# A change to a kernel

A Trainium2 kernel in raw Bass. Each change is traced through the code before it is run; then its result is given, and at the end why.

## The inputs

From the reference program:

~~~python
kernel_name = 'mk_seq_preln_d1_jaxref_r8_1acb8f'
_drawn_inputs = setup_inputs
def setup_inputs(seed: int=0):
    np.random.seed(seed)
    _w = jnp.asarray
    def _L0_attn_setup():
        import math
        import jax, jax.numpy as jnp
        import numpy as np
        NUM_HEADS = 32
        HIDDEN = 512
        HEAD_DIM = HIDDEN // NUM_HEADS
        NEG_INF = -1e+30
        def _alibi_slopes(n: int) -> jnp.ndarray:
            cp2 = 2 ** math.floor(math.log2(n))
            base = 2.0 ** (-2.0 ** (-(math.log2(cp2) - 3)))
            slopes = base ** np.arange(1, cp2 + 1, dtype=np.float64)
            if cp2 != n:
                extra_base = 2.0 ** (-2.0 ** (-(math.log2(2 * cp2) - 3)))
                rem = min(cp2, n - cp2)
                extra = extra_base ** np.arange(1, 1 + 2 * rem, 2, dtype=np.float64)
                slopes = np.concatenate([slopes, extra])
            return jnp.asarray(slopes, dtype=jnp.float32)
        key = jax.random.key(seed)
        k1, k2, k3 = jax.random.split(key, 3)
        B, S = (2, 256)
        hidden_states = jax.random.normal(k1, (B, S, HIDDEN), dtype=jnp.float32)
        Wqkv = jax.random.normal(k2, (HIDDEN, NUM_HEADS * HEAD_DIM + 2 * HEAD_DIM), dtype=jnp.float32) * 0.02
        Wo = jax.random.normal(k3, (HIDDEN, HIDDEN), dtype=jnp.float32) * 0.02
        return {'hidden_states': hidden_states, 'Wqkv': Wqkv, 'Wo': Wo}
    _L0_attn_in = _L0_attn_setup()
    def _L0_ffn_setup():
        import jax, jax.numpy as jnp
        import numpy as np
        BATCH, TOK, DIM, OUT = (4, 256, 512, 512)
        E, R, TOP_K = (8, 16, 2)
        SCALING = 16.0 / R
        key = jax.random.key(seed)
        ks = jax.random.split(key, 6)
        return {'x': jax.random.normal(ks[0], (BATCH, TOK, DIM), dtype=jnp.float32), 'W_base': jax.random.normal(ks[1], (OUT, DIM), dtype=jnp.float32) / np.sqrt(DIM), 'b_base': jax.random.normal(ks[2], (OUT,), dtype=jnp.float32) * 0.01, 'W_gate': jax.random.normal(ks[3], (E, DIM), dtype=jnp.float32) * 0.01, 'A': jax.random.normal(ks[4], (E, R, DIM), dtype=jnp.float32) / np.sqrt(DIM), 'B': jax.random.normal(ks[5], (OUT, OUT // OUT * R * 0 + R), dtype=jnp.float32)[None].repeat(E, 0) * 0.0 + jax.random.normal(ks[5], (E, OUT, R), dtype=jnp.float32) * 0.02}
    _L0_ffn_in = _L0_ffn_setup()
    _d = {'L0_attn_hidden_states': _L0_attn_in['hidden_states'], 'L0_attn_Wqkv': _L0_attn_in['Wqkv'], 'L0_attn_Wo': _L0_attn_in['Wo'], 'L0_ffn_W_base': _L0_ffn_in['W_base'], 'L0_ffn_b_base': _L0_ffn_in['b_base'], 'L0_ffn_W_gate': _L0_ffn_in['W_gate'], 'L0_ffn_A': _L0_ffn_in['A'], 'L0_ffn_B': _L0_ffn_in['B']}
    _x0 = _d['L0_attn_hidden_states']
    _d['L0_attn_hidden_states'] = jax.random.normal(jax.random.fold_in(jax.random.key(seed), 1), (2, 1024, 512), dtype=_x0.dtype)
    del _x0
    return _d
def setup_inputs(seed=0):
    import zlib
    import numpy as np
    out = dict(_drawn_inputs(seed))
    spreads = {}
    factors = {'L0_ffn_b_base': 8.0}
    for name, (base, spread) in spreads.items():
        noise = np.random.default_rng([zlib.crc32(name.encode()), seed]).standard_normal(out[name].shape)
        drawn = base * np.exp(spread * noise) if base else spread * noise
        out[name] = jnp.asarray(drawn.astype(out[name].dtype))
    for name, factor in factors.items():
        out[name] = (out[name] * factor).astype(out[name].dtype)
    return out
~~~

## The kernel

This version passes the check below. Parts that the changes do not touch are left out, as marked.

~~~python
from contextlib import ExitStack
import concourse.bass as bass
from concourse import mybir
F32 = mybir.dt.float32
BF16 = mybir.dt.bfloat16
U32 = mybir.dt.uint32
ALU = mybir.AluOpType
ACT = mybir.ActivationFunctionType
AX_X = mybir.AxisListType.X
P = 128
B, S, D = 2, 1024, 512
H, DH = 32, 16
E, R = 8, 16
KC = D // P
CH = 512
QT = CH // P
NCH = B * S // CH
UH = 4
PAIRS = H // UH // 2
NB = 2 * PAIRS
NK = B * NB
NU = 2 * NK
# ... lines 23 to 26 left out
ROWS = ROW_MAX + 3
N_STAIR = P // DH - 1
STAIR_ROWS = ROWS + N_STAIR
# ... lines 30 to 32 left out
TURN_AFTER = 3
LAG = 2
XW = E * R + E
NT = B * S // P
LINKS_PER_TILE = 16
class Chain:
    def __init__(self, eng, sem):
        self.eng, self.sem, self.n, self.i, self.per = eng, sem, 0, None, 0
    def link(self, ins, plain_next=False):
        ins.then_inc(self.sem, 1)
        self.n += 1
        self.eng.wait_ge(self.sem, self.n if self.i is None else self.n + self.i * self.per)
        if plain_next:
            self.eng.nop(nofuse=True)
    def enter(self, i, per):
        self.i, self.per, self.first = i, per, self.n
# ... lines 49 to 70 stand in the diff
SC0 = [sum(HALVES[:n]) for n in range(NTI + 1)]
NSC = SC0[NTI]
def pe_order(k):
    work = []
    for n, (late, t, off) in enumerate(TILES):
        w = CH - off
        if 1 <= k <= NK:
            work.append((UH // HALVES[n] * w, ("scores", k - 1, (n, 0))))
        m, v = (k - 1, n - LAG) if n >= LAG else (k - 2, n - LAG + NTI)
        if 0 <= m < NK:
            work.append((UH * (CH - TILES[v][2]), ("values", m, v)))
        if 1 <= k <= NK and HALVES[n] == 2:
# ... lines 83 to 112 stand in the diff
        def sem(name):
            return ctx.enter_context(nc.semaphore(name))
        q_dram = nc.dram_tensor("q_dram", (NCH, 3, D, CH), BF16, kind="Internal").ap()
        m_dram = nc.dram_tensor("m_dram", (NU, 3, UH * QT, P), BF16, kind="Internal").ap()
        o_dram = nc.dram_tensor("o_dram", (NU, P, CH), F32, kind="Internal").ap()
        sum_dram = nc.dram_tensor("sum_dram", (NU, UH, CH), F32, kind="Internal").ap()
        rcp_dram = nc.dram_tensor("rcp_dram", (NU, UH, CH), F32, kind="Internal").ap()
        AR = PAIRS * CH
        arena = sb("arena", [P, 2 * AR * 2 + H * CH])
        q_op = arena[:, 4 * AR:4 * AR + H * CH].bitcast(BF16)
        q_op_pairs = q_op[:, :].rearrange("p (l g n) -> p l g n", g=PAIRS, l=2)
        def heads_of(c):
            return arena[:, c * 2 * AR:c * 2 * AR + AR].rearrange("p (g q) -> p g q", g=PAIRS)
# ... lines 126 to 143 left out
        lora_sb = sb("lora_sb", [P, D])
        bias_sb = sb("bias_sb", [P, D])
        ident = sb("ident", [P, P])
        future = sb("future", [P, CH])
        kmask = sb("kmask", [P, 3])
        iota = sb("iota", [P, E])
# ... lines 150 to 153 left out
        stats = sb("stats", [P, QT, 6])
        mv = sb("mv", [P, QT, 2])
        ve = sb("ve", [P, QT])
        lnv = sb("lnv", [P, QT])
# ... lines 158 to 166 stand in the diff
        xn2T = x_sb[:, 1, 2:4].rearrange("p r (k q) -> p r k q", k=KC)
        old_w = wqkv_sb[:, :, :].rearrange("p k n -> p (k n)")
        att = old_w[:, 0:2 * D].rearrange("p (r g q) -> p r g q", r=2, g=PAIRS)
        y_sb = old_w[:, 2 * D:4 * D].rearrange("p (r d) -> p r d", r=2)
        ff = sb("ff", [P, 2, 64])
        idx8 = sb("idx8", [P, 2, 8], U32)
        hw = sb("hw", [P, 2, E * R])
        hwT = sb("hwT", [P, 2, P])
        psum = ctx.enter_context(nc.psum_tensor("psum", [P, 8, 512], F32))
        ident_in_sem = sem("ident_in_sem")
        w_in = sem("w_in")
        c_in = sem("c_in")
# ... lines 179 to 193 left out
        vt_full = sem("vt_full")
        v_ready = sem("v_ready")
        k_ready = sem("k_ready")
        dve_chain = sem("dve_chain")
# ... lines 198 to 204 stand in the diff
        m_loaded = sem("m_loaded")
        s_full = sem("s_full")
        exp_done = sem("exp_done")
        diag_done = sem("diag_done")
        pv_done = sem("pv_done")
# ... lines 210 to 214 left out
        heads_in = [sem(f"heads_in{c}") for c in range(NCH)]
        x2_in = [sem(f"x2_in{c}") for c in range(NCH)]
# ... lines 217 to 231 left out
        hwT_ready = sem("hwT_ready")
        z_full = sem("z_full")
        y_ready = sem("y_ready")
        out_sem = [sem("out_sem0"), sem("out_sem1")]
# ... lines 236 to 247 stand in the diff
                sp.dma_start(x_sb[:, 0, t], x_rows[0][:, t]).then_inc(x0_in[t], 16)
            for k in range(KC):
# ... lines 250 to 255 stand in the diff
            for a in range(2):
                sp.dma_start(q_op[ROWS:STAIR_ROWS, a * H * CH:(a + 1) * H * CH], stair_in).then_inc(c_in, 16)
            sp.dma_start(iota[:], iota_in).then_inc(c_in, 16)
# ... lines 259 to 261 left out
            def load_queries(c):
                sp.wait_ge(q_loaded, 16 * 6 * c)
                sp.wait_ge(q_stored, 16 * 4 * (c + 1))
                for n, (a, _) in enumerate(PARTS):
                    sp.dma_start(q_op_pairs[DH * n:DH * (n + 1), c % 2].rearrange("d g (h q) -> d (g h) q", q=CH),
                                 q_dram[c, a].rearrange("(h d) q -> d h q", d=DH)).then_inc(q_loaded, 16)
            def load_pair(g, i=None):
# ... lines 269 to 273 left out
                for late in range(2):
                    for n, (a, _) in enumerate(PARTS):
                        sp.dma_start(q_op_pairs[DH * n:DH * (n + 1), late, bass.ds(gi, 1)].rearrange("d g (h q) -> d (g h) q", q=CH),
                                     q_dram[NCH // 2 + late, a, bass.ds(gi * P, P)].rearrange("(h d) q -> d h q", d=DH)
# ... lines 278 to 280 left out
            def store_unit(u, i=None):
                uu = at_loop(u, i, 4)
# ... lines 283 to 287 left out
                sp.dma_start(o_dram[bass.ds(uu, 1)].rearrange("u p q -> (u p) q"), o_sb[:, u % 2]).then_inc(o_stored, 16)
                ones = DH * (1 - (u // 2) % 2)
                sp.dma_start(sum_dram[bass.ds(uu, 1)].rearrange("u j q -> (u j) q"),
# ... lines 291 to 299 stand in the diff
                    sp.wait_ge(m_loaded, at_loop(16 * u, i, 64))
                    plain_next()
                sp.dma_start(q_op[ROW_MAX:ROWS, bass.ds(unit_col(u, 0, i), UH * CH)],
                             m_dram[bass.ds(uu, 1)].rearrange("u a n q -> (u a) (n q)")).then_inc(m_loaded, 16)
            def load_sums(b):
                sp.wait_ge(o_stored, 32 * 2 * NB * (b + 1))
                if b:
                    sp.wait_ge(rcp_stored, 16 * b)
                sp.dma_start(sums[:], sum_dram[2 * NB * b:2 * NB * (b + 1)].rearrange("u j (s q) -> (u j s) q", s=2)
                             ).then_inc(sums_in, 16)
            def store_rcps(b):
                sp.wait_ge(rcp_ready, b + 1)
                sp.dma_start(rcp_dram[2 * NB * b:2 * NB * (b + 1)].rearrange("u j (s q) -> (u j s) q", s=2), sums[:]
                             ).then_inc(rcp_stored, 16)
            def load_heads(c):
# ... lines 315 to 322 stand in the diff
                        sp.dma_start(heads_of(c)[p0:p0 + DH], o_c[s, p0:p0 + DH]).then_inc(heads_in[c], 16)
                        sp.dma_start(rcps_of(c)[p0:p0 + DH],
                                     r_c[s, j:j + 1].broadcast_to((DH, PAIRS, CH))).then_inc(heads_in[c], 16)
# ... lines 326 to 337 stand in the diff
            sp.dma_start(wb_sb[:], wb.rearrange("(k p) n -> p k n", p=P)).then_inc(w2_in, 16)
            sp.dma_start(ag_sb[:], ag.rearrange("(k p) n -> p k n", p=P)).then_inc(w2_in, 16)
            sp.dma_start(lora_sb[:], lora).then_inc(w2_in, 16)
            sp.dma_start(bias_sb[:], bias).then_inc(w2_in, 16)
            step(0)
            sp.wait_ge(k_ready, NCH)
            sp.wait_ge(v_ready, NCH)
            sp.dma_start(x2_of(0), x_rows[0]).then_inc(x2_in[0], 16)
            step(1)
            with sp.Fori(0, PAIRS - 1) as i:
# ... lines 348 to 350 left out
            step(NB)
# ... lines 352 to 364 left out
            sp.wait_ge(pv_done, NTI * NK)
# ... lines 366 to 371 left out
            with sp.Fori(0, NT // 2) as i:
                for s in range(2):
                    sp.wait_ge(y_ready, i * 2 + s + 1)
                    plain_next()
                    sp.dma_start(out_rows[bass.ds(i * 2 + s, 1)].rearrange("n p d -> (n p) d"), y_sb[:, s]).then_inc(out_sem[s], 16)
# ... lines 377 to 379 left out
        def _(pe):
            def transposes(c, tiles=range(QT)):
                for t in tiles:
# ... lines 383 to 386 left out
                    for k in range(KC):
                        last = nc.tensor.transpose(psum[:, NSB + n % 2, k * P:(k + 1) * P],
                                                   x_sb[:, c % 2, t, k * P:(k + 1) * P], ident[:])
                    last.then_inc(turned, 1)
# ... lines 391 to 399 left out
            def project(c, m, slots):
                if m == 0:
                    pe.wait_ge(xnT_ready, QT * (c + 1))
                width = P if m < 4 else 112
                bank = ring_bank(c, m)
                for k in range(KC):
                    last = nc.tensor.matmul(bank[0:width], wqkv_sb[:, k, P * m:P * m + width], xnT[:, c % 2, k, :],
                                            start=(k == 0), stop=(k == KC - 1))
                    if k == KC - 1:
                        last.then_inc(proj_full, 1)
                    for r in slots[len(slots) * k // KC:len(slots) * (k + 1) // KC]:
                        max_slot(0, r, None)
            def values(c):
                bank = ring_bank(c, 5)
                pe.wait_ge(proj_free, 5 * c + 5)
                for t in range(QT):
# ... lines 416 to 432 stand in the diff
                    pe.wait_ge(q_loaded, 16 * 6 * 2)
                b = k // NB
# ... lines 435 to 441 stand in the diff
                last.then_inc(slot_full, 1)
            def scores(m, at, i):
                n, hp = at
# ... lines 445 to 457 stand in the diff
                    if diag:
                        last = nc.tensor.matmul(at[:, 0:P], k_op[0:STAIR_ROWS, b, t * P:(t + 1) * P],
                                                q_op[0:STAIR_ROWS, bass.ds(col, P)], start=True, stop=True)
                    if diag < w:
                        last = nc.tensor.matmul(at[:, diag:w], k_op[0:ROWS, b, t * P:(t + 1) * P],
                                                q_op[0:ROWS, bass.ds(col + diag, w - diag)], start=True, stop=True)
# ... lines 464 to 477 stand in the diff
                                            probs[:, n % 4, j, 0:CH - off], start=(t == 0), stop=(t == last_tile))
                last.then_inc(pv_done, 1)
            def step(k, i=None):
                for what, m, n in pe_order(k):
                    if k == 1 and what == "scores" and n == (0, 1):
                        values(NCH - 1)
                    if k == NK and what == "scores" and n in OUT_AMONG:
                        tile, g = divmod(OUT_AMONG.index(n), PAIRS)
                        out_proj(tile, None, (g,))
                    if k == NK and what == "scores" and n == (TURN_AT, 0):
                        turn_xn2(0, None)
# ... lines 489 to 495 stand in the diff
                for g in some:
                    last = nc.tensor.matmul(psum[:, n % 2], att[:, n % 2, g, :], wo_sb[:, g, :], start=(g == 0), stop=(g == PAIRS - 1))
                if g == PAIRS - 1:
                    last.then_inc(y_full, 1)
            def turn_xn2(n, i):
# ... lines 501 to 503 left out
                for k in range(KC):
                    last = nc.tensor.transpose(psum[:, 2 + n % 2, k * P:(k + 1) * P], xn2[:, n % 2, k * P:(k + 1) * P], ident[:])
                last.then_inc(turned2, 1)
            def base_and_lora_in(n, i):
# ... lines 508 to 510 left out
                for k in range(KC):
                    last = nc.tensor.matmul(psum[:, 4, 0:XW], xn2T[:, n % 2, k, :], ag_sb[:, k, :], start=(k == 0), stop=(k == KC - 1))
                last.then_inc(h_full, 1)
# ... lines 514 to 517 left out
            def turn_hw(n, i):
# ... lines 519 to 521 left out
                nc.tensor.transpose(psum[:, 5, 0:P], hw[:, n % 2], ident[:]).then_inc(hw_turned, 1)
            def lora_out(n, i):
                pe.wait_ge(hwT_ready, at_loop(n + 1, i, 2))
                nc.tensor.matmul(psum[:, 6 + n % 2], hwT[:, n % 2], lora_sb[:], start=False, stop=True).then_inc(z_full, 1)
# ... lines 526 to 533 left out
                    base_and_lora_in(n - 1, i)
                if 2 <= n:
                    lora_out(n - 2, i)
# ... lines 537 to 543 stand in the diff
                    pe.wait_ge(k_ready, 1)
                    pe.wait_ge(q_loaded, 16 * 6)
                for m in range(5):
                    project(c, m, among.get((c, m), ()))
                    if m == 0 and c:
                        values(c - 1)
                    if m in (1, 2) and c + 1 < NCH:
                        transposes(c + 1, (2 * m - 2, 2 * m - 1))
            for b in range(B):
                if b:
                    pe.wait_ge(k_ready, NCH)
                    pe.wait_ge(q_loaded, 16 * 6 * 2 * PAIRS)
                    step(NB * b)
                step(NB * b + 1)
                if b:
                    pe.wait_ge(q_loaded, 16 * 6 * 2 * (1 + PAIRS))
# ... lines 560 to 562 left out
            pe.wait_ge(w2_in, 16 * N_W2)
# ... lines 564 to 574 left out
        def _(act):
# ... lines 576 to 580 left out
            def xnT_copies(c, tiles=range(QT)):
                for t in tiles:
# ... lines 583 to 586 left out
                    nc.scalar.copy(xnT[:, c % 2, :, t * P:(t + 1) * P],
                                   psum[:, NSB + n % 2].rearrange("p (k q) -> p k q", k=KC)).then_inc(xnT_ready, 1)
            def query_hi(c, m):
# ... lines 590 to 595 left out
                nc.scalar.mul(q4[:, n % 2], psum[:, 5 + RING.index((c, m)) % 3], QSCALE).then_inc(proj_free, 1)
                act.wait_ge(proj_free, 5 * c + m + 1)
                nc.scalar.copy(qpart[:, n % 4, 0], q4[:, n % 2]).then_inc(q_hi_ready, 1)
            def keys_values(c):
# ... lines 600 to 603 left out
                nc.scalar.copy(kv[:], psum[0:112, 5 + RING.index((c, 4)) % 3]).then_inc(proj_free, 1)
            act.dma_start(ident[:], ident_in).then_inc(ident_in_sem, 16)
            act.dma_start(kmask[:], kmask_in).then_inc(w_in, 16)
# ... lines 607 to 618 left out
            def exps(m, n, i):
                w = CH - TILES[n][2]
                if NTI * m + n == 2:
                    act.wait_ge(q_stored, 16 * 4 * NCH)
                if NTI * m + n >= 4:
                    act.wait_ge(pv_done, at_loop(NTI * m + n - 3, i, 2 * NTI))
                heads = UH // HALVES[n]
                for hp in range(HALVES[n]):
                    idx = NSC * m + SC0[n] + hp
                    act.wait_ge(s_full, at_loop(idx + 1, i, 2 * NSC))
                    b0 = NSB + 2 * (idx % 2)
                    if heads == 2:
                        src = psum[:, b0:b0 + 2, 0:w]
                    else:
                        src = psum[:, b0:b0 + 2].rearrange("p b q -> p (b q)")[:, 0:UH * w].rearrange("p (j q) -> p j q", j=UH)
# ... lines 634 to 643 stand in the diff
            def step(k, i=None):
# ... lines 645 to 651 stand in the diff
                    if k == NK and n == NTI - 1:
                        guess(1, None)
            def guess(n, i):
# ... lines 655 to 658 left out
            def copy_xn2T(n, i):
# ... lines 660 to 662 left out
                nc.scalar.copy(xn2T[:, n % 2], psum[:, 2 + n % 2].rearrange("p (k q) -> p k q", k=KC)).then_inc(xn2T_ready, 1)
# ... lines 664 to 666 left out
            def copy_hwT(n, i):
# ... lines 668 to 670 left out
                nc.scalar.copy(hwT[:, n % 2], psum[:, 5, 0:P]).then_inc(hwT_ready, 1)
# ... lines 672 to 699 left out
        def _(dve):
# ... lines 701 to 708 left out
            def statistics(c):
                for t in range(QT):
# ... lines 711 to 714 left out
                    last = nc.vector.bn_stats(stats[:, t], x_sb[:, c % 2, t])
                link(last)
                for t in range(QT):
                    last = nc.vector.bn_aggr(mv[:, t], stats[:, t])
                link(last)
                nc.vector.tensor_scalar(ve[:], mv[:, :, 1], EPS, None, ALU.add).then_inc(var_ready, 1)
            def normalised(c, tiles):
# ... lines 722 to 725 left out
                for t in tiles:
                    nc.vector.tensor_scalar(x_sb[:, c % 2, t], x_sb[:, c % 2, t], mv[:, t, 0:1], rstd[:, t:t + 1],
                                            ALU.subtract, ALU.mult).then_inc(xn_ready, 1)
            def split_queries(c, m):
# ... lines 730 to 733 left out
                nc.vector.tensor_tensor(qpart[:, n % 4, 2], q4[:, n % 2], qpart[:, n % 4, 1], ALU.subtract).then_inc(q_split, 1)
            def split_keys(c, piece):
# ... lines 736 to 742 left out
                elif piece == 3:
                    link(nc.vector.tensor_tensor(k_part[:, 2], k_rest[:], k_part[:, 1], ALU.subtract))
                elif piece == 4:
                    link(nc.vector.tensor_scalar(k_sum[:], k_part[:, 0], kmask[0:96, 0:1], None, ALU.mult))
                elif piece == 5:
                    link(nc.vector.scalar_tensor_tensor(k_sum[:], k_part[:, 1], kmask[0:96, 1:2], k_sum[:], ALU.mult, ALU.add))
                else:
                    nc.vector.scalar_tensor_tensor(k_op[0:96, c // 2, (c % 2) * CH:(c % 2 + 1) * CH], k_part[:, 2],
                                                   kmask[0:96, 2:3], k_sum[:], ALU.mult, ALU.add).then_inc(k_ready, 1)
            KEY_PIECES = 7
            def copy_values(c):
                dve.wait_ge(vt_full, c + 1)
                v = psum[:, 5 + RING.index((c, 5)) % 3, 0:QT * 112].rearrange("p (t n) -> p t n", t=QT)[:, :, 96:112]
                nc.vector.tensor_copy(v_op[:, QT * c:QT * (c + 1), 0, 0:DH], v)
# ... lines 757 to 784 stand in the diff
                    dst = negm[:, late, where, :].rearrange("p (j t) -> p j t", t=QT)[:, js[0]:js[-1] + 1, t]
                    nc.vector.tensor_reduce(dst, psum[:, idx % NSB, 0:len(js) * width].rearrange("p (a k) -> p a k", a=len(js)),
                                            AX_X, ALU.max, negate=True).then_inc(slot_free, 1)
# ... lines 788 to 790 left out
            dve.wait_ge(ones_set, 1)
            for c in range(2):
                statistics(c)
# ... lines 794 to 800 stand in the diff
                        step(0, None, (r,))
                        if n < KC and m * KC + n < KEY_PIECES:
                            split_keys(c - 1, m * KC + n)
# ... lines 804 to 807 left out
                    if c + 2 < NCH and m < 3:
# ... lines 809 to 815 left out
            copy_values(NCH - 1)
            for piece in range(KEY_PIECES):
                step(1, None, range(2 * piece, 2 * piece + 2))
                split_keys(NCH - 1, piece)
            step(1, None, range(2 * KEY_PIECES, NSL))
            for b in range(B):
                if b:
                    step(NB * b)
                    step(NB * b + 1)
                    step(NB * b + 2)
                    reciprocals(0)
                    step(NB * b + 3)
                with dve.Fori(0, PAIRS - 1 - b) as i:
                    step(NB * b + 2 + 2 * b, i)
                    step(NB * b + 3 + 2 * b, i)
            def residual(n, i):
                dve.wait_ge(y_full, at_loop(n + 1, i, 2))
                if n >= 2:
                    dve.wait_ge(x1b_ready, at_loop(n - 1, i, 2))
                nc.vector.tensor_tensor(x1[:, n % 2], x2_of(n // QT)[:, bass.ds(at_loop(n % QT, i, 2), 1)].rearrange("p n d -> p (n d)"), psum[:, n % 2], ALU.add).then_inc(x1_ready, 1)
                dve.wait_ge(x1_ready, at_loop(n + 1, i, 2))
                link(nc.vector.bn_stats(stats[:, n % 2], x1[:, n % 2]), plain_next=True)
                link(nc.vector.bn_aggr(mv[:, n % 2], stats[:, n % 2]))
                nc.vector.tensor_scalar(ff[:, n % 2, 1:2], mv[:, n % 2, 1:2], EPS, None, ALU.add).then_inc(var2_ready, 1)
            def norm2(n, i):
# ... lines 841 to 844 left out
                nc.vector.tensor_scalar(xn2[:, n % 2], x1[:, n % 2], mv[:, n % 2, 0:1], ff[:, n % 2, 3:4],
                                        ALU.subtract, ALU.mult).then_inc(xn2_ready, 1)
            def route_first(n, i):
# ... lines 848 to 853 left out
                nc.vector.tensor_tensor(f[:, 5:6], f[:, 17:18], f[:, 16:17], ALU.subtract).then_inc(gap_ready, 1)
# ... lines 855 to 868 left out
            def finish(n, i):
# ... lines 870 to 873 left out
                nc.vector.tensor_tensor(y_sb[:, n % 2], x1b[:, n % 2], psum[:, 6 + n % 2], ALU.add).then_inc(y_ready, 1)
# ... lines 875 to 901 left out
        def _(pool):
# ... lines 903 to 906 left out
                    pool.wait_ge(q_stored, 16 * n)
                pool.dma_start(q_dram[c, :, P * m:P * (m + 1)].rearrange("a r q -> r a q"),
                               qpart[:, n % 4]).then_inc(q_stored, 16)
# ... lines 910 to 924 stand in the diff
                pool.wait_ge(pool_chain, at_loop(k + 3, i, 16))
                nc.gpsimd.tensor_tensor(out=m_rest[:], in0=m_rest[:], in1=mp[:, 1], op=ALU.subtract).then_inc(pool_chain, 1)
                pool.wait_ge(pool_chain, at_loop(k + 4, i, 16))
                plain_next()
                nc.gpsimd.tensor_copy(mp[:, 2], m_rest[:]).then_inc(m_split, 1)
            def zero_future(m, late, i):
                for n, (l, t, off) in enumerate(TILES):
                    if l != late or t < QT * late:
                        continue
                    pool.wait_ge(exp_done, at_loop(NSC * m + SC0[n + 1], i, 2 * NSC))
                    plain_next()
                    d = probs[:, n % 4, :, 0:P]
# ... lines 937 to 948 stand in the diff
            def normalise(n, i):
                c = n // QT
                if n >= 2:
                    pool.wait_ge(y_full, at_loop(n - 1, i, 2))
                tok = bass.ds(at_loop((n % QT) * P, i, 2 * P), P)
                nc.gpsimd.tensor_tensor(out=att[:, n % 2], in0=heads_of(c)[:, :, tok], in1=rcps_of(c)[:, :, tok],
                                        op=ALU.mult).then_inc(att_ready, 1)
            def add_bias(n, i):
# ... lines 957 to 959 left out
                nc.gpsimd.tensor_tensor(out=x1b[:, n % 2], in0=x1[:, n % 2], in1=bias_sb[:], op=ALU.add).then_inc(x1b_ready, 1)
            def ffn_step(n, i=None):
                if 2 <= n < NT:
# ... lines 963 to 974 stand in the diff
                    step(NB * b)
                step(NB * b + 1)
                with pool.Fori(0, PAIRS - 1 - b) as i:
                    step(NB * b + 2, i)
                    step(NB * b + 3, i)
            step(NK - 2)
            step(NK - 1)
            step(NK)
            pool.wait_ge(w2_in, 16 * N_W2)
            for n in range(QT):
                ffn_step(n)
            for c in range(1, NCH):
                pool.wait_ge(heads_in[c], 16 * 4 * UH)
# ... lines 988 to 991 left out
def constants():
    import numpy as np
    bf16 = np.dtype("bfloat16")
    def parts(a, n):
        out, rest = [], np.asarray(a, np.float64)
        for _ in range(n):
            out.append(rest.astype(np.float32).astype(bf16))
            rest = rest - out[-1].astype(np.float64)
        return out
    slopes = ((2.0 ** (-(2.0 ** (3 - np.log2(H))))) ** np.arange(1, H + 1)).astype(np.float32).astype(np.float64)
    pos = np.arange(S, dtype=np.float64)
    slope_rows = [np.broadcast_to(a[:, None], (H, S)) for a in parts(slopes, 3)]
    q_rows = np.stack(slope_rows + slope_rows + parts(-slopes[:, None] * pos[None, :], 4))
    q_rows = q_rows.reshape(N_ALIBI, PAIRS, UH, 2, 2, CH).transpose(0, 4, 1, 3, 2, 5).reshape(N_ALIBI, 2 * H * CH)
    one = np.ones(S)
    stairs = [DH * r for r in range(1, N_STAIR + 1)]
    k_rows = np.stack([pos % P] * 3 + [pos - pos % P] * 3 + [one] * 7 + [pos % P >= r for r in stairs]).astype(bf16)
    kmask = np.zeros((P, 3), np.float32)
    for n, (_, b) in enumerate(PARTS):
# ... lines 1011 to 1016 stand in the diff
        "qalibi": q_rows,
        "stair": np.tile([np.where(pos[:P] < r, -1e30, 0.0) for r in stairs], (1, H * QT)).astype(bf16),
        "iota": np.broadcast_to(np.arange(E, dtype=np.float32), (P, E)).copy(),
    }
def kernel(L0_attn_hidden_states, L0_attn_Wqkv, L0_attn_Wo, L0_ffn_W_base, L0_ffn_b_base, L0_ffn_W_gate, L0_ffn_A, L0_ffn_B):
    import numpy as np
    import concourse.bacc as bacc
    from concourse.bass_utils import run_bass_kernel_spmd as run
    w = np.asarray(L0_attn_Wqkv)
    w_q = w[:, :D].reshape(D, PAIRS, UH, 2, DH).swapaxes(2, 3).reshape(D, D)
    arrays = {
        "x": np.asarray(L0_attn_hidden_states).reshape(B * S, D),
        "wqkv": np.concatenate([w_q] + [w[:, D:D + DH]] * len(PARTS) + [w[:, D + DH:]], axis=1),
# ... lines 1030 to 1038 left out
    for name, a in arrays.items():
        a = np.ascontiguousarray(a)
        fed[f"in_{name}"] = a
        args.append(nc.dram_tensor(f"in_{name}", a.shape, mybir.dt.from_np(a.dtype), kind="ExternalInput").ap())
# ... lines 1043 to 1046 left out
~~~

## The check

Each version is built for the chip and then run in the instruction-level simulator with its race detector on. The run must end, and the outputs must be finite and agree with the reference within bounds. A version can fail by a data race, a semaphore race, a deadlock, NaN or inf, wrong values, a read of memory that it has not written, or a refusal by the build. The simulator fills memory that was never written with NaN and refuses most reads of bytes that still belong to an earlier tile.

## Change 1, to the kernel above

~~~diff
--- before.py
+++ after.py
@@ -49,22 +49,38 @@
     def leave(self, times):
         assert self.n - self.first == self.per
         self.n, self.i = self.first + times * self.per, None
+def unit(k, late):
+    return 2 * k + 1 - late
 def max_slots(late):
-    out = []
-    for t in range(QT):
-        if late:
-            out += [("full", late, t, (j,)) for j in range(UH)]
-        per = 2 if t < 2 else 1
-        out += [("diag", late, t, tuple(range(j, j + per))) for j in range(0, UH, per)]
-    return out
-EARLY_SLOTS = len(max_slots(0))
-SLOTS = max_slots(0) + max_slots(1)
-TURN = [EARLY_SLOTS + TURN_AFTER, len(SLOTS) + 1]
-SLOTS.insert(TURN[0], ("turn", 0, None, None))
-SLOTS.insert(TURN[1], ("turn", 1, None, None))
+    full = [[("full", late, t, (j,)) for j in range(UH)] for t in range(QT)]
+    diag = [[("diag", late, t, tuple(range(j, j + per))) for j in range(0, UH, per)] for t, per in enumerate((2, 2, 1, 1))]
+    if not late:
+        return sum(diag, [])
+    return full[0] + full[1] + diag[0] + full[2] + diag[1] + full[3] + diag[2] + diag[3]
+LATE_SLOTS, EARLY_SLOTS = len(max_slots(1)), len(max_slots(0))
+FIRST_SLOTS = max_slots(0) + max_slots(1) + [("turn", 1, None, None)]
+SLOTS = max_slots(1) + max_slots(0)
+SLOTS.insert(LATE_SLOTS + TURN_AFTER, ("turn", 1, None, None))
+SLOTS.insert(TURN_AFTER, ("turn", 0, None, None))
 NSL = len(SLOTS)
 NSB = 3
-TILES = [(0, t, P * t) for t in range(QT)] + [(1, t, max(0, P * (t - QT))) for t in range(2 * QT)]
+LATE_END = LATE_SLOTS + 1
+assert len(FIRST_SLOTS) == NSL - 1
+def slots_of(k):
+    return FIRST_SLOTS if k == 0 else SLOTS if k < NK else [("turn", 0, None, None)]
+def slot_index(k, r):
+    return r if k == 0 else NSL * k - 1 + r
+def reduced(u):
+    k, late = u // 2, 1 - u % 2
+    if k == 0:
+        return EARLY_SLOTS + late * LATE_SLOTS
+    return slot_index(k, LATE_END if late else NSL)
+def turned_by(u):
+    k, late = u // 2, 1 - u % 2
+    if late:
+        return slot_index(k, slots_of(k).index(("turn", 1, None, None)) + 1)
+    return slot_index(k + 1, slots_of(k + 1).index(("turn", 0, None, None)) + 1)
+TILES = [(1, t, max(0, P * (t - QT))) for t in range(2 * QT)] + [(0, t, P * t) for t in range(QT)]
 NTI = len(TILES)
 DIAGS = 2 * QT
 HALVES = [2 if CH - off > 256 else 1 for _, _, off in TILES]
@@ -83,30 +99,34 @@
             work.append((UH // 2 * w, ("scores", k - 1, (n, 1))))
         if k == NK + 1 and n == LAG - 1:
             break
-    slots = [("slot", k, r) for r in range(NSL)] if k < NK else []
+    slots = [("slot", k, r) for r in range(len(slots_of(k)))] if k <= NK else []
+    cost = [slot_time(slots_of(k)[r]) for _, _, r in slots]
     total = sum(w for w, _ in work)
     out, done, put = [], 0, 0
     for w, piece in work:
+        while put < len(slots) and sum(cost[:put + 1]) <= SLOTS_AHEAD * cost[0] + sum(cost) * done / total:
+            out.append(slots[put])
+            put += 1
         done += w
-        upto = min(NSL - 1, round(NSL * done / (SLOTS_BY * total)))
-        out += slots[put:upto]
-        put = max(put, upto)
         out.append(piece)
     return out + slots[put:]
-OUT_AMONG = [(0, 0), (1, 0), (2, 0), (3, 0), (9, 0), (9, 1), (10, 0), (11, 0)]
-TURN_AT = 8
-def early_slots():
+def slot_time(slot):
+    kind, _, t, js = slot
+    return P if kind == "turn" else CH if kind == "full" else len(js) * (P * (t + 1) + CH // 8)
+OUT_AMONG = [(1, 1), (2, 1), (3, 1), (4, 1), (7, 0), (9, 0), (10, 0), (11, 0)]
+TURN_AT = 9
+def first_slots():
     out, r = {}, 0
-    for (c, m), n in EARLY_COUNTS.items():
+    for (c, m), n in FIRST_COUNTS.items():
         out[c, m] = range(r, r + n)
         r += n
-    assert r == NSL
+    assert r == len(FIRST_SLOTS)
     return out
-EARLY_COUNTS = {(2, 0): 4, (2, 1): 4, (2, 2): 4, (2, 3): 6, (2, 4): 6, (3, 0): 5, (3, 1): 4, (3, 2): 4, (3, 3): 4, (3, 4): 1}
+FIRST_COUNTS = {(2, 0): 4, (2, 1): 4, (2, 2): 4, (2, 3): 4, (2, 4): 6, (3, 0): 7, (3, 1): 6, (3, 2): 5, (3, 3): 1}
 RING = [(c, m) if m != "v" else (c - 1, 5) for c in range(NCH) for m in ([0, "v", 1, 2, 3, 4] if c else range(5))] + [(NCH - 1, 5)]
-SLOTS_BY = 0.92
+SLOTS_AHEAD = 1.0
 assert NSC % 2 == 0 and NSL % NSB == 0 and NTI % 4 == 0
-def build(nc, x, wqkv, wo, wb, ag, lora, bias, ident_in, future_in, kmask_in, kalibi_in, qalibi_in, stair_in, iota_in, out):
+def build(nc, x, wqkv, wo, wb, ag, lora, bias, ident_in, identb_in, future_in, kmask_in, kalibi_in, qalibi_in, stair_in, iota_in, out):
     with ExitStack() as ctx:
         def sb(name, shape, dt=F32):
             return ctx.enter_context(nc.sbuf_tensor(name, shape, dt))
@@ -158,9 +178,10 @@
         rstd = sb("rstd", [P, QT])
         newt = sb("newt", [P, QT])
         negm = sb("negm", [P, 2, 2, UH * QT])
-        m_t = sb("m_t", [UH * QT, 2, P])
-        m_rest = sb("m_rest", [UH * QT, P])
-        m_part = sb("m_part", [UH * QT, 2, 3, P], BF16)
+        m_part = sb("m_part", [P, 2, 3, UH * QT], BF16)
+        m_rest = sb("m_rest", [P, UH * QT])
+        m_t = sb("m_t", [3 * UH * QT, 2, P], BF16)
+        identb = sb("identb", [P, P], BF16)
         o_sb = sb("o_sb", [P, 2, CH])
         sums = sb("sums", [P, 2 * P])
         x1, x1b, xn2 = x_sb[:, 0, 0:2], x_sb[:, 0, 2:4], x_sb[:, 1, 0:2]
@@ -198,7 +219,6 @@
         q_loaded = sem("q_loaded")
         slot_full = sem("slot_full")
         slot_free = sem("slot_free")
-        max_late = sem("max_late")
         pool_chain = sem("pool_chain")
         m_split = sem("m_split")
         m_stored = sem("m_stored")
@@ -236,12 +256,12 @@
         block = ctx.enter_context(nc.Block())
         x_rows = x.rearrange("(c t p) d -> c p t d", t=QT, p=P)
         out_rows = out.rearrange("(n p) d -> n p d", p=P)
-        N_W, N_C, N_W2 = 5, 7, 5
+        N_W, N_C, N_W2 = 5, 8, 5
         def at_loop(base, i, per):
             return base if i is None else base + i * per
         def unit_col(u, j, i):
             g, s = (u % (2 * NB)) // 4, (u // 2) % 2
-            return at_loop((((PAIRS * (u % 2) + g) * 2 + s) * UH + j) * CH, i, 2 * UH * CH)
+            return at_loop((((PAIRS * (1 - u % 2) + g) * 2 + s) * UH + j) * CH, i, 2 * UH * CH)
         @block.sync
         def _(sp):
             for t in range(QT):
@@ -250,6 +270,7 @@
                 sp.dma_start(wqkv_sb[:, k], wqkv[P * k:P * (k + 1)]).then_inc(w_in, 16)
             sp.dma_start(x_sb[:, 1], x_rows[1]).then_inc(x_in[1], 16)
             sp.dma_start(future[:], future_in).then_inc(c_in, 16)
+            sp.dma_start(identb[:], identb_in).then_inc(c_in, 16)
             for b in range(B):
                 sp.dma_start(k_op[ROW_ALIBI:STAIR_ROWS, b, :], kalibi_in).then_inc(c_in, 16)
             sp.dma_start(q_op[ROW_ALIBI:ROW_MAX, :], qalibi_in).then_inc(c_in, 16)
@@ -291,9 +312,9 @@
                              o_sb[ones:P:VW, u % 2]).then_inc(o_stored, 16)
             def max_rows(u, i=None):
                 uu = at_loop(u, i, 4)
-                sp.wait_ge(m_split, at_loop(u + 1, i, 4))
+                sp.wait_ge(slot_free, at_loop(turned_by(u), i, 2 * NSL))
                 plain_next()
-                sp.dma_start(m_dram[bass.ds(uu, 1)].rearrange("u a n q -> n (u a) q"), m_part[:, u % 2]).then_inc(m_stored, 16)
+                sp.dma_start(m_dram[bass.ds(uu, 1)].rearrange("u a n q -> (u a n) q"), m_t[:, u % 2]).then_inc(m_stored, 16)
                 sp.wait_ge(m_stored, at_loop(16 * (u + 1), i, 64))
                 plain_next()
                 if u:
@@ -315,8 +336,8 @@
                 b = c // 2
                 sp.wait_ge(rcp_stored, 16 * (b + 1))
                 units = slice(2 * NB * b, 2 * NB * (b + 1))
-                o_c = o_dram[units].rearrange("(g s l) p q -> l s p g q", s=2, l=2)[c % 2]
-                r_c = rcp_dram[units].rearrange("(g s l) j q -> l s j g q", s=2, l=2)[c % 2]
+                o_c = o_dram[units].rearrange("(g s l) p q -> l s p g q", s=2, l=2)[1 - c % 2]
+                r_c = rcp_dram[units].rearrange("(g s l) j q -> l s j g q", s=2, l=2)[1 - c % 2]
                 for j in range(UH):
                     for s in range(2):
                         p0 = VW * j + DH * s
@@ -326,12 +347,12 @@
             def step(k, i=None):
                 if k >= 2:
                     store_unit(2 * k - 3, i)
+                if 1 <= k <= NK:
+                    max_rows(2 * k - 1, i)
                 if k < NK:
                     max_rows(2 * k, i)
                 if 1 <= k <= NK:
                     store_unit(2 * k - 2, i)
-                if k < NK:
-                    max_rows(2 * k + 1, i)
             load_queries(0)
             load_queries(1)
             sp.dma_start(wo_sb[:], wo.rearrange("(k p) n -> p k n", p=P)).then_inc(w2_in, 16)
@@ -416,17 +437,16 @@
                     last = nc.tensor.transpose(bank[:, 112 * t:112 * (t + 1)], kv[:, t * P:(t + 1) * P], ident[0:112, 0:112])
                 last.then_inc(vt_full, 1)
             def max_slot(k, r, i):
-                kind, late, t, js = SLOTS[r]
-                idx, per = NSL * k + r, 2 * NSL
+                kind, late, t, js = slots_of(k)[r]
+                idx, per = slot_index(k, r), 2 * NSL
                 if idx >= NSB:
                     pe.wait_ge(slot_free, at_loop(idx - NSB + 1, i, per))
                 bank = psum[:, idx % NSB]
                 if kind == "turn":
-                    if late:
-                        pe.wait_ge(max_late, at_loop(k + 1, i, 2))
-                    else:
-                        pe.wait_ge(slot_free, at_loop(NSL * k + EARLY_SLOTS, i, per))
-                    nc.tensor.transpose(bank[0:UH * QT, 0:P], negm[:, late, 0, :], ident[:]).then_inc(slot_full, 1)
+                    u = 2 * k if late else 2 * k - 1
+                    pe.wait_ge(m_split, at_loop(u + 1, i, 4))
+                    nc.tensor.matmul(bank[0:3 * UH * QT, 0:P], m_part[:, u % 2].rearrange("p a n -> p (a n)"), identb[:],
+                                     start=True, stop=True).then_inc(slot_full, 1)
                     return
                 if k == 0 and r == EARLY_SLOTS:
                     pe.wait_ge(k_ready, 2)
@@ -435,7 +455,7 @@
                 width = P * (t + 1) if kind == "diag" else CH
                 k0 = CH * late if kind == "diag" else 0
                 for a, j in enumerate(js):
-                    col = unit_col(2 * k + late, j, i) + t * P
+                    col = unit_col(unit(k, late), j, i) + t * P
                     last = nc.tensor.matmul(bank[:, a * width:(a + 1) * width], q_op[0:ROW_MAX, bass.ds(col, P)],
                                             k_op[0:ROW_MAX, b, k0:k0 + width],
                                             start=True, stop=True)
@@ -445,13 +465,13 @@
                 late, t, off = TILES[n]
                 b, w = m // NB, CH - off
                 if t == 0 and hp == 0:
-                    pe.wait_ge(m_loaded, at_loop(16 * (2 * m + late + 1), i, 64))
+                    pe.wait_ge(m_loaded, at_loop(16 * (unit(m, late) + 1), i, 64))
                 heads = UH // HALVES[n]
                 idx = NSC * m + SC0[n] + hp
                 if idx >= 2:
                     pe.wait_ge(exp_done, at_loop(idx - 1, i, 2 * NSC))
                 for a in range(heads):
-                    col = unit_col(2 * m + late, heads * hp + a, i) + off
+                    col = unit_col(unit(m, late), heads * hp + a, i) + off
                     at = psum[:, NSB + 2 * (idx % 2) + (a if heads == 2 else a * w // CH)]
                     at = at[:, 0:w] if heads == 2 else at[:, a * w % CH:a * w % CH + w]
                     diag = P if t >= QT * late else 0
@@ -464,14 +484,14 @@
                 last.then_inc(s_full, 1)
             def values_product(m, n, i):
                 late, t, off = TILES[n]
-                b, u = m // NB, 2 * m + late
+                b, u = m // NB, unit(m, late)
                 if t == 0 and not u:
                     pe.wait_ge(v_ready, NCH)
                 if t == 0 and u:
                     pe.wait_ge(o_copied, at_loop(u, i, 4))
                 pe.wait_ge(exp_done, at_loop(NSC * m + SC0[n + 1], i, 2 * NSC))
                 if t >= QT * late:
-                    pe.wait_ge(diag_done, at_loop(DIAGS * m + QT * late + t - QT * late + 1, i, 2 * DIAGS))
+                    pe.wait_ge(diag_done, at_loop(DIAGS * m + QT * (1 - late) + t - QT * late + 1, i, 2 * DIAGS))
                 last_tile = QT * (1 + late) - 1
                 for j in range(UH):
                     last = nc.tensor.matmul(psum[VW * j:VW * (j + 1), 7, off:CH], v_op[:, b * (S // P) + t, m % 2, :],
@@ -489,7 +509,7 @@
                     {"slot": max_slot, "scores": scores, "values": values_product}[what](m, n, i)
             def out_proj(n, i, some=range(PAIRS)):
                 if n == 0 and 0 in some:
-                    pe.wait_ge(slot_free, NSL * NK)
+                    pe.wait_ge(slot_free, NSL * NK - 1)
                 pe.wait_ge(att_ready, at_loop(n + 1, i, 2))
                 if n >= 2:
                     pe.wait_ge(x1_ready, at_loop(n - 1, i, 2))
@@ -537,7 +557,7 @@
             pe.wait_ge(ident_in_sem, 16)
             transposes(0)
             pe.wait_ge(w_in, 16 * N_W)
-            among = early_slots()
+            among = first_slots()
             for c in range(NCH):
                 if c == 2:
                     pe.wait_ge(c_in, 16 * N_C)
@@ -634,10 +654,10 @@
                     nc.scalar.activation(probs[:, n % 4, heads * hp:heads * (hp + 1), 0:w], src, ACT.Exp).then_inc(exp_done, 1)
                     if hp == 0 and n == LAG - 1 and m:
                         copy_unit(2 * m - 1, i)
-                    if hp == 0 and n == QT + LAG - 1:
+                    if hp == 0 and n == 2 * QT + LAG - 1:
                         copy_unit(2 * m, i)
             def copy_unit(u, i=None):
-                act.wait_ge(pv_done, at_loop(NTI * (u // 2) + (NTI if u % 2 else QT), i, 2 * NTI))
+                act.wait_ge(pv_done, at_loop(NTI * (u // 2) + (NTI if u % 2 else 2 * QT), i, 2 * NTI))
                 if u >= 2:
                     act.wait_ge(o_stored, at_loop(32 * (u - 1), i, 128))
                 nc.scalar.copy(o_sb[:, u % 2], psum[:, 7]).then_inc(o_copied, 1)
@@ -645,7 +665,7 @@
                 m = k - 1
                 for n in range(NTI):
                     exps(m, n, i)
-                    if k == NK and n == 5:
+                    if k == NK and n == 7:
                         guess(0, None)
                     if k == NK and n == TURN_AT:
                         copy_xn2T(0, None)
@@ -757,28 +777,28 @@
                 nc.vector.tensor_copy(v_op[:, QT * c:QT * (c + 1), 1, DH:VW], v).then_inc(v_ready, 1)
             def step(k, i=None, some=range(NSL)):
                 for r in some:
-                    kind, late, t, js = SLOTS[r]
-                    idx = NSL * k + r
+                    kind, late, t, js = slots_of(k)[r]
+                    idx = slot_index(k, r)
                     if kind == "turn":
-                        u = 2 * k + late
-                        if late:
-                            dve.wait_ge(slot_free, at_loop(idx, i, 2 * NSL))
-                            nc.vector.tensor_tensor(negm[:, 1, 0, :], negm[:, 1, 0, :], negm[:, 1, 1, :], ALU.min
-                                                    ).then_inc(max_late, 1)
+                        u = 2 * k if late else 2 * k - 1
                         dve.wait_ge(slot_full, at_loop(idx + 1, i, 2 * NSL))
                         if u >= 2:
-                            dve.wait_ge(m_split, at_loop(u - 1, i, 4))
-                        nc.vector.tensor_copy(m_t[:, u % 2], psum[0:UH * QT, idx % NSB, 0:P]).then_inc(slot_free, 1)
+                            dve.wait_ge(m_stored, at_loop(16 * (u - 1), i, 64))
+                        nc.vector.tensor_copy(m_t[:, u % 2], psum[0:3 * UH * QT, idx % NSB, 0:P]).then_inc(slot_free, 1)
                         continue
                     dve.wait_ge(slot_full, at_loop(idx + 1, i, 2 * NSL))
                     width = P * (t + 1) if kind == "diag" else CH
                     where = 1 if kind == "full" else 0
                     if kind == "diag":
+                        if late and js[0] == 0:
+                            done = slot_index(k, slots_of(k).index(("full", 1, t, (UH - 1,))) + 1)
+                            dve.wait_ge(slot_free, at_loop(done, i, 2 * NSL))
                         if i is not None:
                             dve.nop(nofuse=True)
                         for a, j in enumerate(js):
                             keys = psum[:, idx % NSB, a * width:(a + 1) * width]
-                            last = nc.vector.tensor_tensor_reduce(keys, keys, future[:, CH - width:CH], -1.0, 3e38, ALU.add, ALU.min,
+                            last = nc.vector.tensor_tensor_reduce(keys, keys, future[:, CH - width:CH], -1.0,
+                                                                  negm[:, 1, 1, j * QT + t:j * QT + t + 1] if late else 3e38, ALU.add, ALU.min,
                                                                   negm[:, late, 0, j * QT + t:j * QT + t + 1])
                         last.then_inc(slot_free, 1)
                         continue
@@ -794,7 +814,7 @@
                 normalised(c, range(QT))
             dve.wait_ge(w_in, 16 * N_W)
             dve.wait_ge(c_in, 16 * N_C)
-            among = early_slots()
+            among = first_slots()
             for c in range(NCH):
                 for m in range(5):
                     for n, r in enumerate(among.get((c, m), ())):
@@ -910,15 +930,14 @@
             def plain_next():
                 pool.nop(nofuse=True)
             def split_max(u, i):
-                pool.wait_ge(slot_free, at_loop(NSL * (u // 2) + TURN[u % 2] + 1, i, 2 * NSL))
-                if u >= 2:
-                    pool.wait_ge(m_stored, at_loop(16 * (u - 1), i, 64))
+                late = 1 - u % 2
+                pool.wait_ge(slot_free, at_loop(reduced(u), i, 2 * NSL))
                 plain_next()
                 k = 4 * u
-                mt, mp = m_t[:, u % 2], m_part[:, u % 2]
-                nc.gpsimd.tensor_copy(mp[:, 0], mt).then_inc(pool_chain, 1)
+                m, mp = negm[:, late, 0, :], m_part[:, u % 2]
+                nc.gpsimd.tensor_copy(mp[:, 0], m).then_inc(pool_chain, 1)
                 pool.wait_ge(pool_chain, at_loop(k + 1, i, 16))
-                nc.gpsimd.tensor_tensor(out=m_rest[:], in0=mt, in1=mp[:, 0], op=ALU.subtract).then_inc(pool_chain, 1)
+                nc.gpsimd.tensor_tensor(out=m_rest[:], in0=m, in1=mp[:, 0], op=ALU.subtract).then_inc(pool_chain, 1)
                 pool.wait_ge(pool_chain, at_loop(k + 2, i, 16))
                 plain_next()
                 nc.gpsimd.tensor_copy(mp[:, 1], m_rest[:]).then_inc(pool_chain, 1)
@@ -937,12 +956,12 @@
                     nc.gpsimd.affine_select(out=d, in_=d, compare_op=ALU.is_ge, fill=0.0, base=0,
                                             pattern=[[0, UH], [1, P]], channel_multiplier=-1).then_inc(diag_done, 1)
             def step(k, i=None):
-                for late in range(2):
+                for late in (1, 0):
                     if k:
                         zero_future(k - 1, late, i)
                     if k < NK:
-                        split_max(2 * k + late, i)
-                    if k == NK - 1 and not late:
+                        split_max(unit(k, late), i)
+                    if k == NK - 1 and late:
                         pool.wait_ge(heads_in[0], 16 * 4 * UH)
                         normalise(0, None)
                         normalise(1, None)
@@ -963,12 +982,11 @@
                     normalise(n, i)
                 if n:
                     add_bias(n - 1, i)
-            among = early_slots()
             for c in range(NCH):
                 for m in range(4):
+                    if c == NCH - 1 and m == 2:
+                        split_max(0, None)
                     store_queries(c, m)
-                    if TURN[0] in among.get((c, m), ()):
-                        split_max(0, None)
             split_max(1, None)
             for b in range(B):
                 if b:
@@ -1011,6 +1029,7 @@
         kmask[DH * n:DH * (n + 1), b] = 1.0
     return {
         "ident": np.eye(P, dtype=np.float32),
+        "identb": np.eye(P, dtype=np.float32).astype(bf16),
         "future": np.triu(np.full((P, CH), -1e30, np.float32), CH - P + 1) + 0.0,
         "kmask": kmask,
         "kalibi": k_rows,
~~~

### Trace

1. Hunks in order.
- Slot tables: late and early units change order. `unit`, `FIRST_SLOTS`, `slot_index`, `reduced`, `turned_by` appear, and the early unit's turn moves into the next step.
- `pe_order`: emits slots for `k <= NK`. `FIRST_COUNTS` and `OUT_AMONG` change.
- Buffers: `m_part` becomes [P,2,3,16] BF16, `m_rest` [P,16], `m_t` [96,2,128] BF16, `identb` is new. `max_late` is dropped, `N_C` becomes 8, `unit_col` flips.
- SP: loads `identb`. `max_rows` waits on `slot_free`. `load_heads` and the order in `step` flip.
- PE: the turn is a bf16 matmul after `m_split`. Indices go through `unit`, and the `out_proj` wait loses one.
- ACT: `copy_unit` thresholds move to 2*QT.
- DVE: the turn copies 96 rows. Late diag reductions take a `negm` column as their initial value.
- Pool: `split_max` reads `negm`. Step order flips and the prologue position changes.
- Host: `identb` constant.

2. Slot counts. QT=4, UH=4. Late has 16 full slots and 2+2+4+4=12 diag slots, so `LATE_SLOTS`=28 and `EARLY_SLOTS`=12. `SLOTS` is 40 plus two turns, so NSL=42, divisible by NSB=3. `FIRST_SLOTS` is 12+28+1=41, which the assert wants. `FIRST_COUNTS` sums to 4+4+4+4+6+7+6+5+1=41. Turn 1 is inserted at 31 and turn 0 at 3, which pushes turn 1 to 32. Late slots therefore end at index 28, and `LATE_END`=29 is right.

3. Numbering. Step 0 holds indices 0..40. Step k starts at 42k-1, so step 1 starts at 41. PAIRS=4, NB=8, NK=16. Step 15 starts at 629 and ends at 670, and step 16 is the single turn at 671. The period 84 is divisible by 3, so banks agree inside loops.

4. Does the prologue lock? Slot 40 is the turn of unit 0, in project (3,3). PE waits `m_split` >= 1. Pool runs `split_max(0, None)` before `store_queries(3, 2)`, waiting `slot_free` >= `reduced(0)` = 12+28 = 40. Slots 0..39 lie in projects up to (3,2) by the counts (40 before the last 1), so DVE can free them first. Pool's earlier stores need only earlier query pieces. No cycle shows in the printed lines.

5. Is `negm` overwritten while Pool still reads it? Step k's late reductions write `negm[:, 1, 0]`, which Pool read for unit 2(k-1). DVE has by then done turn 1 of step k-1, whose `slot_full` came from a PE matmul that waited `m_split` >= u+1. For early columns, turn 0 at index 3 of step k precedes the early diags at 30 onward. Both reuses are ordered through `pe.wait_ge(m_split, at_loop(u + 1, i, 4))`.

6. `m_part[:, u % 2]` reuse: Pool for unit 2k waits index 29 of step k, past turn 1 of step k-1 (unit 2k-2). For unit 2k+1 it waits all of step k, past turn 0 (unit 2k-1). `slot_free` of those turns follows their matmuls. `m_t` reuse is guarded by `dve.wait_ge(m_stored, at_loop(16 * (u - 1), i, 64))`, which is the store of unit u-2. Ordered.

7. Late diag with the initial column: DVE waits `slot_free` up to the row's last full slot (j=3). The order `full[0] + full[1] + diag[0] + ...` puts each full group before its diag group, so the wait is on earlier work of the same queue and also makes the [P,1] operand visible. The VectorE page of the Trainium skill warns of stale per-partition operands without a semaphore; this wait supplies one. Whether the builder takes an AP there is not shown.

8. New matmul: bf16 stationary [128, 96], bf16 moving identity [128,128], fp32 PSUM out of 96 partitions × 128, start=True. It lies inside one bank. `m_dram` for one unit is 3×16 = 96 rows, in the (a n) order of the `m_t` rows. Parts are already bf16, so the copy back is exact. `identb` is covered by `c_in` 16*8, and `constants` places it in the `build` order.

9. Early unit hand-off, last trip. Unit 2k+1's turn is slot 0-kind of step k+1, so unit 31 (k=15, early) needs step 16's turn. PE: `slots = ... if k <= NK else []` with `slots_of(16) = [("turn", 0, None, None)]`, so idx = 42*16-1+0 = 671. It waits `m_split` >= 32. Pool's `step(NK - 1)` runs `split_max(unit(15,0)=31)`, so the matmul issues and raises `slot_full` to 672.

10. Who on DVE copies slot 671? The calls: step 0 and step 1 in the prologue. For b=0, `Fori(0, PAIRS - 1 - b)` makes 3 trips of `step(2, i)` and `step(3, i)`: steps 2..7. For b=1: steps 8, 9, 10, `reciprocals(0)`, 11, then 2 trips of 12 and 13: steps 12..15. `def residual` follows directly. No `step(NK)` is among these calls.

11. Could an unseen line hold it? DVE lines 875 to 901 are left out. The hunk before them, `@@ -794,7 +814,7 @@`, and the one after, `@@ -910,15 +930,14 @@`, both carry offset 20, so nothing was inserted or changed between. In the version before, `pe_order` gave slots only for `k < NK`, so a DVE `step(NK)` there would have waited `slot_full` above NSL*NK for ever. The passing kernel therefore cannot contain that call. It would have had to be added, and no hunk adds it.

12. Values that follow. DVE's `slot_free` total is 41 + 15*42 = 671. The `out_proj` wait, NSL*NK-1 = 671, is met. For unit 31, `max_rows` waits `turned_by(31)` = `slot_index(16, 0 + 1)` = 672. Only DVE increments `slot_free` in the printed lines, so 672 does not come. `max_rows(31)` is called only from SP `step(16)` (`2 * k - 1`). If that call sits in the left-out SP lines, SP stops there; if it did not, unit 31 would never be loaded either.

13. Consequence. PE `scores(15, ...)` at the first early tile waits `m_loaded` >= 16*(31+1) = 512, but only 31 loads arrive, giving 496. PE stops, so `exp_done`, `pv_done` and the output projections behind them stop too. SP, stuck at 672, also never reaches `store_unit(30)` within step 16. Every schedule ends here.

14. Remaining places. `copy_unit(2 * m)` waits `NTI*m + 2*QT`, the late unit's eight tiles; consistent. `diag_done` uses QT*(1-late), matching Pool's `(1, 0)` order. `load_heads` takes l = 1 - c%2, matching late = even unit. The final turn would use bank 671%3 = 2, beside `out_proj`'s banks 0 and 1. SBUF use shrinks per partition in `m_part` and `m_rest`.

15. Weighing. The tables, reuse orders and layouts agree. The certain fault is the missing consumer of slot 671: `slot_free` stops at 671 against a wait for 672. A refusal over the AP initial value is only a possibility. The forecast is a hang near the end of attention.

Verdict before the run: it deadlocks (chance of passing: 6 in 100).

### Result

The version deadlocked.

~~~text
DeadlockException: Deadlock detected!
simulate(): machine quiescent with 9 timeline(s) still parked — deadlock:
  The program has branches, so an instruction said to be still to come may never run.
  Core 0: SP is stuck at I-784 (EventSemaphore, just before kernel.py:317): slot_free (Sem128) is 671 and must be >= 672. Everything found on this core that adds to it has run; DVE I-10612 (ISA, kernel.py:800) is the last in program order.
  Core 0: DVE is stuck at I-8258 (TensorTensor, kernel.py:855): y_full (Sem151) is 1 and must be >= 2. PE I-5082 (Matmult, kernel.py:517) would add 1, but comes 46 instructions after I-5024, where PE is stuck; 8 more instructions would add to it.
  Core 0: PE is stuck at I-5024 (EventSemaphore, just before kernel.py:479): m_loaded (Sem132) is 496 and must be >= 512. SP I-790 (DMACopy, kernel.py:323) would add 16, but comes 4 instructions after I-784, where SP is stuck.
  Core 0: PL is stuck at I-9783 (EventSemaphore, just before kernel.py:956): exp_done (Sem134) is 314 and must be >= 316. ACT I-6318 (Activation, kernel.py:654) would add 1, but ACT is stuck at it; 5 more instructions would add to it.
  Core 0: ACT is stuck at I-6318 (Activation, kernel.py:654): s_full (Sem133) is 314 and must be >= 315. PE I-5028 (Matmult, kernel.py:482) would add 1, but comes 4 instructions after I-5024, where PE is st
~~~

## Trying a fix

Steps 10 to 13 found it: SP's `slot_free` stays at 671 against 672, and PE's `m_loaded` at 496 against 512. DVE must copy slot 671 before `residual`, where it is parked. The bank-2 slot also belongs under `out_proj`'s wait, so that wait becomes `NSL * NK`.

~~~diff
--- before.py
+++ after.py
@@ -510,5 +510,5 @@
             def out_proj(n, i, some=range(PAIRS)):
                 if n == 0 and 0 in some:
-                    pe.wait_ge(slot_free, NSL * NK - 1)
+                    pe.wait_ge(slot_free, NSL * NK)
                 pe.wait_ge(att_ready, at_loop(n + 1, i, 2))
                 if n >= 2:
@@ -849,4 +849,5 @@
                     step(NB * b + 2 + 2 * b, i)
                     step(NB * b + 3 + 2 * b, i)
+            step(NK, None, range(len(slots_of(NK))))
             def residual(n, i):
                 dve.wait_ge(y_full, at_loop(n + 1, i, 2))
~~~

DVE's added copy waits `slot_full` 672 and `m_stored` 480, neither of which needs later work of DVE, and raises `slot_free` to 672. SP then loads unit 31 and `m_loaded` reaches 512. PE issues the turn before `out_proj`, so the stronger wait closes no cycle, and it frees bank 2 before the feed-forward transposes. The remaining risk is a fault in the tail that the hang hid, in left-out lines or in the values; it looks small. Chance of passing: 87 in 100.

The patched version passed the check.

The run confirms that DVE's copy cures the hang, though the patched version was not run on a chip. `NSL * NK` in `out_proj` adds more order than needed: it writes banks 0 and 1, last used by slots 669 and 670, while slot 671 lies in bank 2. "belongs under `out_proj`'s wait" is therefore false. PE gives up starting `out_proj` before that copy lands. No run tested this hunk alone.

## Why change 1 failed

The deciding rule comes from the code: a wait above the total of all increments never ends. Before the change both turns of a step lay inside it, slots existed only for `k < NK`, and `max_rows` waited on `m_split`, so the same DVE calls sufficed. A chip would hang as well (not run); the Trainium skill's page on debugging hangs lists unsatisfiable semaphore waits as a cause.

The trace in hindsight. The forecast was right, by the true cause. Step 10, which lists the DVE calls and finds no step 16, decided it, with the counts of steps 12 and 13.

False steps: step 1, "`m_t` [96,2,128] BF16" and "copies 96 rows", and step 8, "3×16 = 96 rows": UH*QT is 16, so `3 * UH * QT` is 48, which also makes the stationary operand [128, 48] and the output 48 partitions. Step 5, "early diags at 30 onward": they begin at index 29, after the 28 late slots and one turn; the ordering still holds.

Step 11 inferred left-out DVE lines from equal hunk offsets, and step 12 left the place of SP's `step(16)` open; the message settles both. The runs settle step 7's doubt that the builder takes the AP initial value. The passing run of the patched version shows no second fault behind the hang.

To carry over. When a software pipeline moves a piece of work into the following step, check that every engine with a part in that piece runs the extra final step, and compare the total of increments with the largest wait on each semaphore.
